# A change to a kernel

A Trainium2 kernel in raw Bass. Each change is traced through the code before it is run; then its result is given, and at the end why.

## The inputs

From the reference program:

~~~python
kernel_name = 'mk_adj_preln_d2_adj_r2_905e27'
~~~

The reference program's inputs, by name, type and shape:

~~~text
x: float32 [3327, 256]
adj: float32 [3327, 3327]
L0_gnn_W: float32 [256, 256]
L0_gnn_b: float32 [256]
L1_gnn_W1: float32 [256, 64]
L1_gnn_W2: float32 [64, 64]
L1_gnn_W3: float32 [256, 64]
L1_gnn_U1: float32 [2, 256, 256]
L1_gnn_U2: float32 [2, 256, 256]
L1_gnn_U3: float32 [2, 256, 256]
L1_gnn_gamma: float32 [256]
L1_gnn_beta: float32 [256]
~~~

## The kernel

This version passes the check below. Parts that the changes do not touch are left out, as marked.

~~~python
import concourse.bass as bass
from concourse.bass import OrderedEngineSet
from concourse import mybir
from contextlib import ExitStack
FP32 = mybir.dt.float32
BF16 = mybir.dt.bfloat16
FP16 = mybir.dt.float16
I32 = mybir.dt.int32
ALU = mybir.AluOpType
ACT = mybir.ActivationFunctionType
AX = mybir.AxisListType
P = 128
N = 3327
D = 256
DA = 64
DC = D // P
NT = (N + P - 1) // P
NP = NT * P
# ... lines 19 to 21 left out
DMA = 16
# ... lines 23 to 50 left out
FLIP_AT = (12, 14, 18, 21)
HALF_T = NT // 2
HALF_N = HALF_T * P
CHUNK = 512
# ... lines 55 to 62 left out
TEAMS = [(k, min(TEAM, NT - k)) for k in range(0, NT, TEAM)]
NTEAM = len(TEAMS)
TEAM_STARTS = [t0 for t0, _ in TEAMS]
FLIP_P = 4
P_GROUPS = [(k, min(FLIP_P, NT - k)) for k in range(0, NT, FLIP_P)]
NG = len(P_GROUPS)
def graph_layers(nc, x, adj, w0, b0, w1, w2, w3, u1, u2, u3, gamma, beta, out):
    ctx = ExitStack()
    with ctx:
        def sb(name, shape, dt=FP32):
            return ctx.enter_context(nc.sbuf_tensor(name, shape, dt))
        def sem(name):
            return ctx.enter_context(nc.semaphore(name))
        s_dram = nc.dram_tensor("s_scratch", [NT, P, NP], BF16, kind="Internal").ap()
        x1_dram = nc.dram_tensor("x1_scratch", [P, NT * D], FP32, kind="Internal").ap()
        xa_dram = nc.dram_tensor("xa_scratch", [NT, P, D], FP32, kind="Internal").ap()
# ... lines 79 to 88 stand in the diff
        expo = [expo_all[:, b, :] for b in range(2)]
        natural = [expo[b][:, 0:NP // 2].bitcast(BF16) for b in range(2)]
        window = sb("window", [P, NP + 8])
        scraps = sb("scraps", [P, NP], mybir.dt.uint8)
        terms = scraps[:, 0:N]
        flags_row = scraps[0:1, 0:4 * P].bitcast(FP32)
        probs_t = sb("probs_t", [P, NP])
        q_stage = sb("q_stage", [P, P])
        ident_bf = q_stage[:, 0:P // 2].bitcast(BF16)
        zeros_bf = q_stage[:, P // 2:P].bitcast(BF16)
        s_tile = [sb(f"s_tile{b}", [P, NT, P], BF16) for b in range(2)]
# ... lines 100 to 106 left out
        unused = turned[:, :].bitcast(mybir.dt.uint8)[:, 0:N]
        y_tile = sb("y_tile", [P, D])
        y_in = y_tile
        turned_team = [window[:, b * TEAM * D:(b + 1) * TEAM * D] for b in range(2)]
        q_team = [window[:, (2 * D + b * P) * TEAM:(2 * D + (b + 1) * P) * TEAM] for b in range(2)]
        w1_raw = ht[0][:, 0:DC * DA].rearrange("p (c a) -> p c a", c=DC)
        w2_raw = ht[1][0:DA, 0:DA]
        w1_turned = xfb[0:DA, 0:D]
        s_buf = [s_tile[0], s_tile[1]] + [home[:, c0:c0 + NP // 2].bitcast(BF16).rearrange("p (k q) -> p k q", k=NT)
                                          for home, c0 in ((probs_t, (DC + 1) * D), (window, 0))]
        w0_sb = probs_t[:, 0:DC * D].rearrange("p (c n) -> p c n", c=DC)
# ... lines 118 to 123 stand in the diff
        x1_homes = [(home.rearrange("p (t d) -> p t d", t=n), n) for home, n in (
            (expo[0][:, 0:13 * D], 13), (k_all[:, 1, 0:6 * D], 6), (k_all[:, 0, 2 * D:6 * D], 4), (late_home[:, 0:3 * D], 3))]
        x1_tiles = [home[:, i, :] for home, n in x1_homes for i in range(n)]
        ident = sb("ident", [P, P])
        ones_bf = sb("ones_bf", [P, 1], BF16)
        stats = sb("stats", [P, NT, 6])
        mean = sb("mean", [P, NT])
        var = sb("var", [P, NT])
        rstd = sb("rstd", [P, NT])
        row_n = sb("row_n", [P, NT])
        col_n = sb("col_n", [P, NT])
# ... lines 135 to 215 left out
        bank = [ctx.enter_context(nc.psum_tensor(f"bank{i}", [P, 512], FP32)) for i in range(4)]
        lg = [ctx.enter_context(nc.psum_tensor(f"lg{i}", [P, 2 * CHUNK], FP32)) for i in range(2)]
        flip_ps = bank[0:2]
        pv_ps = bank[2]
        s_ps = bank[3]
        conv_ps = [s_ps, lg[1]]
        x_in = [sem(f"x_in_{g}") for g in range(NTEAM)]
# ... lines 223 to 226 left out
        x1_stored = sem("x1_stored")
        xa_in = sem("xa_in")
        x1_in = sem("x1_in")
        out_done = sem("out_done")
        x_pad = sem("x_pad")
        consts_ready = sem("consts_ready")
        var_ready = sem("var_ready")
        std_ready = sem("std_ready")
        moments_x = sem("moments_x")
        deviations_x = sem("deviations_x")
        norm_x = sem("norm_x")
# ... lines 238 to 244 stand in the diff
        high_second = sem("high_second")
        low_second = sem("low_second")
        y_norm = sem("y_norm")
        y_moments = sem("y_moments")
        y_centred = sem("y_centred")
        gamma_in = sem("gamma_in")
        conv_done = sem("conv_done")
        conv_turned = sem("conv_turned")
        conv_turned_out = sem("conv_turned_out")
        proj_done = sem("proj_done")
        s_made = sem("s_made")
# ... lines 256 to 262 left out
        keys_out = sem("keys_out")
        team_stored = [sem(f"team_stored_{b}") for b in range(2)]
        queries_out = sem("queries_out")
        nat_in = [sem(f"nat_in_{n}") for n in range(2)]
# ... lines 267 to 283 left out
        s_in = [[sem(f"s_in_{n}_{b}") for b in range(2)] for n in range(2)]
        q_in = [[sem(f"q_in_{n}_{b}") for b in range(2)] for n in range(2)]
        xa_stored = [[sem(f"xa_stored_{n}_{b}") for b in range(2)] for n in range(2)]
# ... lines 287 to 290 left out
        fb_ready = [sem(f"fb_ready_{n}") for n in range(2)]
        fb_turned = [sem(f"fb_turned_{n}") for n in range(2)]
        lead_ready = sem("lead_ready")
        x_added = sem("x_added")
        lo_ready = [sem(f"lo_ready_{n}") for n in range(2)]
        logits_used = [sem(f"logits_used_{n}") for n in range(2)]
        p_flipped = [sem(f"p_flipped_{n}") for n in range(2)]
        xa_ready = [sem(f"xa_ready_{n}") for n in range(2)]
        y_out = [sem(f"y_out_{n}") for n in range(2)]
        y_done = [sem(f"y_done_{n}") for n in range(2)]
        qk_out = sem("qk_out")
# ... lines 302 to 307 stand in the diff
            (proj_out, 1),
            *[(xa_stored[n][b], DMA) for n in range(2) for b in range(2)],
            *[(y_stored[n], DMA) for n in range(2)],
            (q_stored[1], DMA),
            *[(s_done[n], 2) for n in range(2)],
            *[(fb_ready[n], 1) for n in range(2)],
            *[(fb_turned[n], 1) for n in range(2)],
            *[(lo_ready[n], 1) for n in range(2)],
            *[(logits_used[n], 2) for n in range(2)],
            *[(p_flipped[n], 1) for n in range(2)],
            *[(xa_ready[n], 2) for n in range(2)],
# ... lines 319 to 322 left out
        V, A, G, T = nc.vector, nc.scalar, nc.gpsimd, nc.tensor
# ... lines 324 to 331 left out
        def by_half(t0, n):
            pieces = []
            for h in range(2):
                k0, k1 = max(t0, HALF_T * h), min(t0 + n, HALF_T * (h + 1))
                if k0 < k1:
                    pieces.append((h, k0, k1))
            return pieces
        def stores_of(g):
            return sum(len(by_half(*TEAMS[f])) for f in range(g % 2, g, 2))
        def at(i, j):
            return i * 4 + j, i * 2 + j // 2, j % 2, i + j // 4, j % 4
        def convolve_all(eng, convolve):
            convolve(at(0, 0), at(0, 1), first=True)
            with eng.Fori(0, NT // 4) as i:
                for j in range(1, 5):
                    convolve(at(i, j), at(i, j + 1))
# ... lines 348 to 351 left out
        def tile4(buf, t, part):
            if isinstance(t, int):
                return buf[:, t, part, :]
            return buf[:, bass.ds(t, 1), part:part + 1, :].rearrange("p a q d -> p (a q d)")
        def dram_tile(buf, t):
            return buf[t] if isinstance(t, int) else buf[bass.ds(t, 1)].rearrange("a p n -> (a p) n")
        def flat(ap):
            return ap.rearrange("p a b -> p (a b)")
        block = ctx.enter_context(nc.Block())
        @block.sync
        def _(sp):
            def spread(v):
                return v.rearrange("(a n) -> a n", a=1).broadcast_to([P, D])
            for g, (t0, n) in enumerate(TEAMS):
                full = min(n, NT - 1 - t0)
                sp.dma_start(xcur[:, t0:t0 + full, :], x[t0 * P:(t0 + full) * P, :].rearrange("(t p) d -> p t d", p=P)).then_inc(
                    x_in[g], DMA)
            sp.wait_ge(x_pad, 1)
            sp.dma_start(xcur[0:TAIL, NT - 1, :], x[(NT - 1) * P:N, :]).then_inc(x_in[NTEAM - 1], DMA)
# ... lines 371 to 374 left out
            sp.dma_start(wqk[:, :, 1, :], w3.rearrange("(c p) n -> p c n", p=P)).then_inc(weights_in, DMA)
            def load_u(s):
                for j, u in enumerate((u1, u2, u3)):
                    sp.dma_start(u_sb[:, j, :, :], u[s].rearrange("(c p) n -> p c n", p=P)).then_inc(u_in[s], DMA)
            load_u(0)
            def store_s(tile):
                t, _, _, _, q = tile
                sp.wait_ge(s_made, t + 1)
                sp.dma_start(dram_tile(s_dram, t), flat(s_buf[q][:, :, :])).then_inc(s_stored[q], DMA)
            with sp.Fori(0, NT // 4) as i:
                for j in range(4):
# ... lines 386 to 393 stand in the diff
                    sp.dma_start(q_dram[0, k0:k1].rearrange("t d p -> d t p"),
                                 q_team[g % 2][DA * (1 - h):DA * (2 - h), (k0 - t0) * P:(k1 - t0) * P].rearrange(
                                     "d (t p) -> d t p", p=P)).then_inc(team_stored[g % 2], DMA)
            for q in range(4):
                sp.wait_ge(s_stored[q], DMA * ((NT + 3 - q) // 4 + 1))
            for s in range(2):
                def load_q(m, b):
                    for h in range(2):
                        sp.dma_start(q_tile[b][DA * h:DA * (h + 1), :], dram_tile(q_dram[s], tile_of(m, b))).then_inc(q_in[s][b], DMA)
                if s == 0:
                    for b in range(2):
                        sp.wait_ge(team_stored[b], DMA * stores_of(NTEAM + (NTEAM + b) % 2))
# ... lines 406 to 409 left out
                def load_s(t, m, b):
                    sp.wait_ge(s_done[s], t + 1)
                    sp.dma_start(flat(s_tile[b][:, :, :]), dram_tile(s_dram, tile_of(m, b))).then_inc(s_in[s][b], DMA)
                load_s(0, 0, 0)
                def load_first_result():
# ... lines 415 to 418 left out
                    for home, n in x1_homes:
                        sp.dma_start(flat(home), x1_dram[:, t0 * D:(t0 + n) * D]).then_inc(x1_in, DMA)
# ... lines 421 to 453 left out
                if s == 0:
# ... lines 455 to 458 left out
                    sp.dma_start(xcur[:, :, :], xa_dram.rearrange("t p d -> p t d")).then_inc(xa_in, DMA)
# ... lines 460 to 462 left out
            for half, (t0, t1) in enumerate(((HALVES[0]), (HALVES[1][0], NT - 1))):
                sp.wait_ge(y_norm, half + 1)
                sp.dma_start(out[t0 * P:t1 * P, :].rearrange("(t p) d -> p t d", p=P), y_all[:, t0:t1, :]).then_inc(out_done, DMA)
            sp.wait_ge(y_norm, 3)
            sp.dma_start(out[(NT - 1) * P:N, :], y_all[0:TAIL, NT - 1, :]).then_inc(out_done, DMA)
            sp.wait_ge(out_done, DMA * 3)
        @block.gpsimd
        def _(pool):
            for m in (ident, ident_bf):
                G.memset(m[:, :], 0.0)
            pool.drain()
            for m in (ident, ident_bf):
# ... lines 475 to 480 stand in the diff
                G.memset(ranks[:, rank:rank + 1], float(rank))
            for slot, (of_t, of_one, way) in enumerate(((0.0, 0.0, -1.0), (0.9, 0.0, 1.0), (0.0, CEILING, 1.0), (-0.1035, 0.0, -1.0))):
                G.memset(ends_t[:, slot:slot + 1], of_t)
                G.memset(ends_c[:, slot:slot + 1], of_one)
                G.memset(sides[:, slot:slot + 1], way)
            G.memset(odd[:, :], 0.0)
            G.memset(lead[:, :, :], 0.0)
            for b in range(2):
                G.memset(natural[b][:, N:NP], 0.0)
            G.memset(window[:, N:NP], 0.0)
            G.memset(window[:, NP:NP + 8], -1.0)
            pool.drain()
# ... lines 493 to 498 stand in the diff
                    pool.dma_start(natural[b][0:TAIL, 0:N], adj[(NT - 1) * P:N, :]).then_inc(nat_in[b], DMA)
                else:
                    pool.dma_start(natural[b][:, 0:N], adj[bass.ds(t * P, P), :]).then_inc(nat_in[b], DMA)
            pool.wait_ge(x_in[NTEAM - 2], DMA)
            for t in range(2):
                load_adj(t, 0, t)
# ... lines 505 to 511 stand in the diff
                    load_adj(i * 2 + b, i, b)
            for b in range(2):
                load_adj(NT - 2 + b, NT // 2 - 1, b)
# ... lines 515 to 523 stand in the diff
                pool.wait_ge(y_out[0], t + 2)
                G.tensor_tensor(y_tile[:, :], y_tile[:, :], tile3(xcur, tile_of(m, b)), ALU.add).then_inc(x_added, 1)
            tiles_loop(pool, low_parts)
            def twice(two):
                return two.rearrange("p (a d) -> p a d", a=1).broadcast_to([P, 2, 2])
            def pairs(four):
                return four.rearrange("p (a d) -> p a d", a=2)
            def first_bracket(t, m, b):
                pool.wait_ge(expo_ready[1], t + 1)
                ends, whole = lead[:, b, 8:12], found[:, b, 4:5]
                G.tensor_tensor(aims[:, :], found[:, b, 1:4:2], found[:, b, 6:7].broadcast_to([P, 2]), ALU.add)
                G.tensor_copy(lead[:, b, 4:7], found[:, b, 4:7])
                G.tensor_copy(scalar_points[:, 0:4:2], found[:, b, 0:4:2])
                G.tensor_scalar(ends, ends_t[:, :], whole, None, ALU.mult)
                G.tensor_scalar(span[:, :], found[:, b, 0:4:2], AIM[1] + GUARD, None, ALU.mult)
                pool.drain()
                G.tensor_tensor(ends, ends, ends_c[:, :], ALU.add)
                G.tensor_tensor(aims[:, :], aims[:, :], span[:, :], ALU.add)
                pool.drain()
                G.tensor_scalar(scalar_points[:, 1:4:2], aims[:, :], -1.0, None, ALU.mult)
                pool.drain()
                for r in range(2):
                    G.tensor_scalar(picked[:, r, 0:4], sides[:, :], scalar_points[:, 2 * r + 1:2 * r + 2], 0.0, ALU.mult, ALU.is_gt)
                    G.tensor_scalar(left_out[:, r, :], sides[:, :], scalar_points[:, 2 * r + 1:2 * r + 2], 0.0, ALU.mult, ALU.is_le)
                pool.drain()
                for r in range(2):
                    G.tensor_tensor(pairs(picked[:, r, 4:8]), pairs(picked[:, r, 0:4]), twice(scalar_points[:, 2 * r:2 * r + 2]), ALU.mult)
                for r in range(2):
                    G.tensor_tensor(ends, ends, left_out[:, r, :], ALU.mult)
                    pool.drain()
                    G.tensor_tensor(ends, ends, picked[:, r, 4:8], ALU.add)
                    pool.drain()
                G.tensor_tensor(span[:, :], lead[:, b, 10:12], lead[:, b, 8:10], ALU.subtract)
                pool.drain()
                G.tensor_copy(lead[:, b, 2:3], span[:, 1:2])
                G.tensor_tensor(lead[:, b, 1:2], span[:, 0:1], lead[:, b, 11:12], ALU.mult).then_inc(lead_ready, 1)
            def centre_result(t, m, b):
                pool.wait_ge(y_moments, t + 1)
                y = tile3(y_all, tile_of(m, b))
                G.tensor_tensor(y, y, mean[:, bass.ds(tile_of(m, b), 1)].broadcast_to([P, D]), ALU.add)
                pool.drain()
                G.tensor_tensor(y, y, gamma_sb, ALU.mult).then_inc(y_centred, 1)
# ... lines 566 to 573 left out
        @block.scalar
        def _(act):
            def deviation_x(g):
                t0, n = TEAMS[g]
                act.wait_ge(moments_x, g + 1)
                A.activation(rstd[:, t0:t0 + n], var[:, t0:t0 + n], ACT.Sqrt).then_inc(deviations_x, 1)
            deviation_x(0)
            for g, (t0, n) in enumerate(TEAMS):
                if g + 1 < NTEAM:
                    deviation_x(g + 1)
                act.wait_ge(norm_x, g + 1)
# ... lines 585 to 591 stand in the diff
                if g == 1:
                    act.wait_ge(s_stored[q], DMA * (c + 1))
                act.wait_ge(adj_flipped, t * NA + g + 9)
                A.activation(flat(s_buf[q][:, k0:k0 + n, :]), flip_ps[1][:, :].bitcast(BF16)[:, 0:n * P], ACT.Copy).then_inc(adj_moved_s, 1)
            def turned_out(t):
                act.wait_ge(conv_turned, t + 1)
                A.activation(flat(xt[:, :, :]), pv_ps[:, 0:D], ACT.Copy).then_inc(conv_turned_out, 1)
            def multiplied_weights():
                act.wait_ge(w1_flipped, 1)
                A.activation(w1_turned, pv_ps[0:DA, 0:D], ACT.Copy).then_inc(w1_moved, 1)
                act.wait_ge(w12_done, 1)
                for slot in (0, 2):
                    last = A.activation(wqk[:, :, slot, :], lg[1][:, CHUNK:CHUNK + DC * DA].rearrange("p (c a) -> p c a", c=DC), ACT.Copy)
                last.then_inc(w12_out, 1)
            def convolve(tile, after, first=False):
                t, _, b, _, _ = tile
                if not first:
                    turned_out(t - 1)
                if after is not None:
                    for g in range(1, NA, 2):
                        move_flipped(after, g)
                act.wait_ge(conv_done, t + 1)
                A.activation(y_tile[:, :], conv_ps[b][:, 0:D], ACT.Copy)
                A.activation(row_n[:, bass.ds(t, 1)], conv_ps[b][:, D:D + 1], ACT.Copy).then_inc(conv_out, 1)
                if first:
                    multiplied_weights()
            for g in range(1, NA, 2):
                move_flipped(at(0, 0), g)
            convolve_all(act, convolve)
            convolve(at(NT // 4, 1), None)
            turned_out(NT - 1)
            act.wait_ge(s_stored[3], DMA * (NT // 4 + 1))
            def query_key(t, m, b):
                k_rows, q_rows = slice(DA * b, DA * (b + 1)), slice(DA * (1 - b), DA * (2 - b))
                act.wait_ge(qk_step, t + 1)
                A.activation(k_all[k_rows, 1, bass.ds(m * P, P)], flip_ps[0][k_rows, 0:P], ACT.Copy)
                act.wait_ge(q_stored[1], DMA * (t + 1))
                A.activation(q_stage[q_rows, :], flip_ps[0][q_rows, 0:P], ACT.Copy).then_inc(qk_out, 1)
            def store_query(t, m, b):
                act.wait_ge(qk_out, t + 2)
                act.dma_start(dram_tile(q_dram[1], tile_of(m, b)), q_stage[DA * (1 - b):DA * (2 - b), :]).then_inc(q_stored[1], DMA)
            def deviation(g):
# ... lines 634 to 639 stand in the diff
                if g >= 2:
                    act.wait_ge(team_stored[g % 2], DMA * stores_of(g))
                for h, k0, k1 in by_half(t0, n):
                    rows, cols = slice(DA * (1 - h), DA * (2 - h)), slice((k0 - t0) * P, (k1 - t0) * P)
                    last = A.activation(q_team[g % 2][rows, cols], flip_ps[g % 2][rows, cols], ACT.Copy)
                last.then_inc(queries_out, 1)
            deviation(0)
            for g, (t0, n) in enumerate(TEAMS):
                if g + 1 < NTEAM:
                    deviation(g + 1)
                act.wait_ge(norm_ready, g + 1)
                for t in range(t0, t0 + n):
# ... lines 652 to 664 stand in the diff
                def exponentials(t, b):
                    act.wait_ge(logits_copied[s], t + 1)
                    A.activation(expo[b][:, 0:N], expo[b][:, 0:N], ACT.Exp, bias=neg_max[b],
                                 accum_out=total[b])
                    act.drain()
                    A.activation(first[:, :], total[b].bitcast(I32), ACT.Copy, scale=FIRST_T[s], bias=FIRST[s] * BITS)
                    A.activation(slack[b], total[b], ACT.Copy, scale=1.0 - NUCLEUS)
                    A.activation(target[b], total[b], ACT.Copy, scale=NUCLEUS)
                    act.drain()
                    A.activation(tried[b][0].bitcast(I32), centre[b], ACT.Identity, scale=FIRST_MEAN[s] * BITS,
                                 bias=first[:, :])
                    A.activation(bias[:, :], slack[b].bitcast(I32), ACT.Copy, scale=SCALAR_POWER[s],
                                 bias=SCALAR_POWER[s] * (SCALAR_AIM[s] * BITS - 256.0 * BITS))
                    act.drain()
                def refine(b, r):
# ... lines 680 to 684 left out
                    A.activation(neg_count[:, :], signs[:, :], ACT.Copy, scale=-0.5, bias=-N / 2.0 - GUARD)
# ... lines 686 to 697 left out
                def diffused(t, m, b):
# ... lines 699 to 702 left out
                    A.activation(xfb[:, 0:D], s_ps[:, 0:D], ACT.Copy, scale=row_inv[:, bass.ds(tile_of(m, b), 1)])
                    last = A.activation(xfb[:, D:2 * D], s_ps[:, 0:D] if s == 0 else s_ps[:, D:2 * D], ACT.Copy,
                                        scale=col_inv[:, bass.ds(tile_of(m, b), 1)])
                    if s == 0:
                        act.drain()
                        last = A.activation(tile4(both, tile_of(m, b), 0), xfb[:, :], ACT.Copy)
                    last.then_inc(fb_ready[s], 1)
                def step(t, m, b):
                    more = not (isinstance(t, int) and t >= NT - 2)
                    for g, (k0, n) in enumerate(P_GROUPS):
                        act.wait_ge(p_flipped[s], t * NG + g + 2)
                        A.activation(probs_t[:, k0 * P:(k0 + n) * P], flip_ps[g % 2][:, 0:n * P], ACT.Copy).then_inc(p_moved[s], 1)
# ... lines 715 to 723 left out
                    A.activation(ht[b][:, :], pv_ps[:, 0:D], ACT.Copy, scale=kept_inv[b]).then_inc(xa_ready[s], 1)
# ... lines 725 to 732 left out
                    A.activation(flat(xfbt[:, :, :]), flip_ps[1][:, :], ACT.Copy)
                    A.activation(flat(xt[:, :, :]), pv_ps[:, D:2 * D], ACT.Copy).then_inc(x_t_ready[s], 1)
# ... lines 735 to 741 left out
                    if s == 0:
                        act.wait_ge(y_stored[0], DMA * (t + 1))
                        A.activation(y_tile[:, :], pv_ps[:, 0:D], ACT.Copy).then_inc(y_out[0], 1)
                    else:
                        y, column = tile3(y_all, tile_of(m, b)), bass.ds(tile_of(m, b), 1)
                        A.activation(y, pv_ps[:, 0:D], ACT.Copy, accum_out=y_sum[:, :]).then_inc(y_out[1], 1)
                        act.drain()
                        A.activation(mean[:, column], y_sum[:, :], ACT.Copy, scale=-1.0 / D)
                        act.drain()
                        A.activation(turned[:, 0:D], y, ACT.Square, bias=mean[:, column], accum_out=var[:, column]).then_inc(y_moments, 1)
                for t in range(2):
                    exponentials(t, t)
                    for r in range(EVALS_SCALAR[s]):
                        refine(t, r)
                diffused(0, 0, 0)
                tiles_loop(act, step)
            act.wait_ge(var_ready, 2)
            A.activation(rstd[:, NT - 1:NT], rstd[:, NT - 1:NT], ACT.Sqrt).then_inc(std_ready, 1)
        @block.tensor
# ... lines 761 to 767 stand in the diff
                for c in range(DC):
                    last = T.transpose(pv_ps[:, c * P:(c + 1) * P], y_tile[:, c * P:(c + 1) * P], ident[:, :])
                last.then_inc(conv_turned, 1)
            def project(t):
                pe.wait_ge(conv_turned_out, t + 1)
                for c in range(DC):
                    last = T.matmul(pv_ps[:, D:2 * D], xt[:, c, :], w0_sb[:, c, :], start=(c == 0), stop=(c == DC - 1))
                last.then_inc(proj_done, 1)
            def multiply_weights():
                for c in range(DC):
                    last = T.transpose(pv_ps[0:DA, c * P:(c + 1) * P], w1_raw[:, c, :], ident[:, :])
                last.then_inc(w1_flipped, 1)
                pe.wait_ge(w1_moved, 1)
# ... lines 781 to 795 stand in the diff
                    last = T.transpose(view[:, k * P:(k + 1) * P], natural[b][:, (k0 + k) * P:(k0 + k + 1) * P], ident_bf[:, :])
                last.then_inc(adj_flipped, 1)
            def convolve(tile, after, first=False):
                t, _, b, _, q = tile
                pe.wait_ge(adj_moved_v, (t + 1) * (NA // 2) + 1)
                pe.wait_ge(adj_moved_s, (t + 1) * (NA // 2) + 1)
                for k in range(NT):
                    if first and k in TEAM_STARTS:
                        pe.wait_ge(low_first, TEAM_STARTS.index(k) + 1)
                    if not first and k == TURN_AT:
# ... lines 806 to 828 stand in the diff
            def query_key(b):
                for c in range(DC):
                    last = T.matmul(flip_ps[0][:, 0:P], flat(wqk[:, c, 1 - b:3 - b, :]), xt[:, c, :], start=(c == 0), stop=(c == DC - 1))
                last.then_inc(qk_step, 1)
            pe.wait_ge(w12_out, 1)
            for g, (t0, n) in enumerate(TEAMS):
                pe.wait_ge(tile_ready, t0 + n)
                if g >= 2:
                    pe.wait_ge(first_x, g - 1)
                for j in range(n):
                    for c in range(DC):
                        last = T.transpose(lg[g % 2][:, (c * n + j) * P:(c * n + j + 1) * P], xcur[:, t0 + j, c * P:(c + 1) * P],
# ... lines 841 to 843 left out
                if g >= 2:
                    pe.wait_ge(keys_out, g - 1)
                    pe.wait_ge(queries_out, g - 1)
                for h, k0, k1 in by_half(t0, n):
                    for c in range(DC):
                        last = T.matmul(flip_ps[g % 2][:, (k0 - t0) * P:(k1 - t0) * P], flat(wqk[:, c, 1 - h:3 - h, :]),
# ... lines 850 to 852 left out
            pe.wait_ge(queries_out, NTEAM)
            pe.wait_ge(low_second, NTEAM)
            for s in range(2):
                r0, r1 = DA * s, DA * (s + 1)
                def logits(t, b, uses, chunks):
                    pe.wait_ge(q_in[s][b], DMA * 2 * uses)
                    for c in chunks:
                        c0, w = LOGIT_CHUNKS[c]
                        pe.wait_ge(logits_used[s], t * NL + c + 1)
                        for h in range(2):
                            last = T.matmul(lg[c % 2][:, h * CHUNK:h * CHUNK + w], q_tile[b][DA * h:DA * (h + 1), :],
                                            k_all[DA * h:DA * (h + 1), s, c0:c0 + w], start=True, stop=True)
                        last.then_inc(logits_ready[s], 1)
                def turn_kept(t, b):
                    pe.wait_ge(xa_ready[s], t + 3)
                    for c in range(DC):
                        last = T.transpose(pv_ps[:, D + c * P:D + (c + 1) * P], ht[b][:, c * P:(c + 1) * P], ident[:, :])
                    last.then_inc(x_turned[s], 1)
# ... lines 871 to 882 stand in the diff
                    more = not (isinstance(t, int) and t >= NT - 2)
                    if more:
                        logits(t + 2, b, m + 2, LOGITS_EARLY)
                    pe.wait_ge(probs_ready[s], t + 1)
                    for g, (k0, n) in enumerate(P_GROUPS):
                        if g >= 2:
                            pe.wait_ge(p_moved[s], t * NG + g - 1)
                        for k in range(n):
                            last = T.transpose(flip_ps[g % 2][:, k * P:(k + 1) * P],
                                               window[:, (k0 + k) * P:(k0 + k + 1) * P], ident[:, :])
                        last.then_inc(p_flipped[s], 1)
# ... lines 894 to 896 left out
                    for g, (k0, n) in enumerate(P_GROUPS):
                        if g >= NG - 2:
                            pe.wait_ge(p_moved[s], t * NG + g + 1)
                        for k in range(k0, k0 + n):
                            last = T.matmul(pv_ps[:, 0:D], probs_t[:, k * P:(k + 1) * P], xcur[:, k, :], start=(k == 0),
# ... lines 902 to 904 left out
                    for c in range(2 * DC):
                        last = T.transpose(flip_ps[1][:, c * P:(c + 1) * P], xfb[:, c * P:(c + 1) * P], ident[:, :])
# ... lines 907 to 914 left out
                    if s == 1:
                        pe.wait_ge(y_loaded[1], DMA * (t + 1))
                        T.matmul(pv_ps[:, 0:D], ident[:, :], y_in[:, :], start=True, stop=False)
                    for j, turned_part in enumerate((xfbt[:, 0:DC, :], xfbt[:, DC:2 * DC, :], xt[:, :, :])):
                        for c in range(DC):
                            last = T.matmul(pv_ps[:, 0:D], turned_part[:, c, :], u_sb[:, j, c, :], start=(s == 0 and j == 0 and c == 0),
# ... lines 921 to 934 left out
        def _(dve):
            for slots, count in free_slots:
                dve.sem_inc(slots, count)
            V.memset(xcur[:, NT - 1, :], 0.0).then_inc(x_pad, 1)
            def over_tiles(row, n):
                return row.rearrange("p (a d) -> p a d", a=1).broadcast_to([P, n, D])
            def moments_of(src, g):
                t0, n = TEAMS[g]
                cols = slice(t0, t0 + n)
                for t in range(t0, t0 + n):
                    V.bn_stats(stats[:, t, :], src[:, t, :])
                dve.drain()
                V.tensor_tensor(mean[:, cols], stats[:, cols, 1], stats[:, cols, 4], ALU.add)
                V.tensor_tensor(rstd[:, cols], stats[:, cols, 1], stats[:, cols, 4], ALU.subtract)
# ... lines 949 to 956 left out
            def input_moments(g):
                dve.wait_ge(x_in[g], DMA * (2 if g == NTEAM - 1 else 1))
                moments_of(xcur, g).then_inc(moments_x, 1)
# ... lines 960 to 968 left out
            for g in range(NTEAM):
                if g + 1 < NTEAM:
                    input_moments(g + 1)
                input_normaliser(g)
            dve.drain()
            dve.wait_ge(consts_ready, 1)
            dve.wait_ge(weights_in, DMA * 5)
            def move_flipped(tile, g):
                t, _, _, c, q = tile
                k0, n = ADJ_GROUPS[g]
                if g == 0:
# ... lines 980 to 985 stand in the diff
                                            in1=pv_ps[:, D:2 * D], op0=ALU.mult, op1=ALU.add).then_inc(proj_out, 1)
            def with_loops(tile):
                t, _, _, _, q = tile
                dve.wait_ge(conv_done, t + 1)
                V.tensor_tensor(tile3(s_buf[q], t), tile3(s_buf[q], t), ident_bf[:, :], ALU.add).then_inc(s_made, 1)
            def convolve(tile, after, first=False):
                if not first:
# ... lines 993 to 1001 stand in the diff
            V.tensor_copy(col_n[:, :], lg[0][:, 0:NT])
            dve.drain()
            V.tensor_copy(deg_inv[:, :], col_n[:, :])
            dve.drain()
            V.tensor_tensor(deg_inv[:, NT - 1:NT], deg_inv[:, NT - 1:NT], ident[:, P - 1:P], ALU.add)
            dve.drain()
            V.reciprocal(deg_inv[:, :], deg_inv[:, :])
            V.tensor_scalar(real_row[:, :], ident[:, P - 1:P], -1.0, 1.0, ALU.mult, ALU.add)
            dve.drain()
            def inverse_sums():
# ... lines 1012 to 1016 left out
            def result_moments(g):
                t0, n = TEAMS[g]
                for t in range(t0, t0 + n):
                    V.scalar_tensor_tensor(out=x1_all[:, t, :], in0=x1_all[:, t, :], scalar=deg_inv[:, t:t + 1], in1=xcur[:, t, :],
                                           op0=ALU.mult, op1=ALU.add)
                dve.drain()
                moments_of(x1_all, g).then_inc(moments, 1)
# ... lines 1024 to 1030 left out
            def keys(g):
                t0, n = TEAMS[g]
                dve.wait_ge(projected, g + 1)
                for h, k0, k1 in by_half(t0, n):
                    rows = slice(DA * h, DA * (h + 1))
                    last = V.tensor_scalar(k_all[rows, 0, (k0 - HALF_T * h) * P:(k1 - HALF_T * h) * P],
                                           flip_ps[g % 2][rows, (k0 - t0) * P:(k1 - t0) * P], 1.0, None, ALU.mult, ALU.add,
                                           accum_out=rest[rows, g:g + 1])
                last.then_inc(keys_out, 1)
            V.memset(rest[:, 0:NTEAM], 0.0)
            dve.drain()
            result_moments(0)
            for g in range(NTEAM):
                if g == 1:
                    with_loops(at(NT // 4, 1))
                    projected_out(NT - 1)
                    dve.drain()
# ... lines 1048 to 1056 stand in the diff
            keys(NTEAM - 1)
            dve.drain()
            def exps(b, c0, c1):
                if isinstance(b, int):
                    return expo_all[:, b, c0:c1]
                return expo_all[:, bass.ds(b, 1), c0:c1].rearrange("p a n -> p (a n)")
            def exps_of_halves(b, c0, c1):
                halves = expo_all[:, :, :].rearrange("p a (h n) -> p a h n", h=2)
                if isinstance(b, int):
                    return halves[:, b, :, c0:c1]
                return halves[:, bass.ds(b, 1), :, c0:c1].rearrange("p a h n -> p (a h) n")
# ... lines 1068 to 1077 left out
            for s in range(2):
                def copy_logits(t, b, chunks):
                    for c in chunks:
                        c0, w = LOGIT_CHUNKS[c]
                        dve.wait_ge(logits_ready[s], t * NL + c + 1)
                        V.tensor_scalar(exps_of_halves(b, c0, c0 + w),
                                             lg[c % 2][:, :].rearrange("p (h n) -> p h n", h=2)[:, :, 0:w], 1.0, None, ALU.mult, ALU.max,
# ... lines 1085 to 1090 left out
                    V.tensor_scalar(of_two(centre_all, b), exps(b, N, N + 1), top[:, :], MEAN_LEAST, ALU.subtract, ALU.max)
# ... lines 1092 to 1101 left out
                def interpolate():
                    V.tensor_tensor(reach[:, :], bracket[:, 2:4], bracket[:, 0:2], ALU.subtract)
# ... lines 1104 to 1110 left out
                def evaluate(b):
# ... lines 1112 to 1114 left out
                    if s == 0:
                        V.scalar_tensor_tensor(out=weight[:, :], in0=under[:, :].bitcast(I32), scalar=float(UNDER_LEAST),
                                               in1=goal.bitcast(I32), op0=ALU.max, op1=ALU.subtract)
# ... lines 1118 to 1122 left out
                    V.tensor_tensor(point[:, 1:2], under[:, :], goal, ALU.subtract)
# ... lines 1124 to 1182 left out
                def rank(b):
# ... lines 1184 to 1207 left out
                    V.scalar_tensor_tensor(out=astray[:, :], in0=past[:, 0:1], scalar=1.0, in1=past[:, picks - 1:picks],
                                           op0=ALU.add, op1=ALU.subtract)
# ... lines 1210 to 1271 left out
                def step(t, m, b):
# ... lines 1273 to 1311 left out
                    with dve.If(dve.snap(left) < 1):
                        dve.nop()
                    with dve.Else():
# ... lines 1315 to 1332 left out
                        with dve.While(left):
# ... lines 1334 to 1349 left out
                            V.scalar_tensor_tensor(out=window[:, 0:N], in0=window[:, 0:N], scalar=0.0, in1=exps(b, 0, N),
                                                   op0=ALU.max, op1=ALU.subtract, accum_out=kept[:, :])
# ... lines 1352 to 1358 left out
                if s == 0:
                    V.tensor_reduce(out=k_sums[:, :], in_=rest[:, 0:NTEAM], axis=AX.X, op=ALU.add)
                else:
                    dve.wait_ge(qk_out, NT + 1)
                    V.tensor_reduce(out=k_sums[:, :], in_=k_all[:, 1, 0:HALF_N - 1], axis=AX.X, op=ALU.add)
                    dve.drain()
                    V.tensor_tensor(k_sums[0:DA, :], k_sums[0:DA, :], k_all[0:DA, 1, HALF_N - 1:HALF_N], ALU.add)
# ... lines 1366 to 1368 left out
                V.tensor_scalar(k_all[DA:P, s, HALF_N - 1:HALF_N], k_sums[DA:P, :], k_other[DA:P, :], 1.0 / N, ALU.add,
# ... lines 1370 to 1389 left out
            def finish(t):
                return V.scalar_tensor_tensor(out=y_all[:, t, :], in0=y_all[:, t, :], scalar=rstd[:, t:t + 1], in1=x1_tiles[t],
# ... lines 1392 to 1398 left out
            V.tensor_scalar(y_all[:, NT - 1, :], y_all[:, NT - 1, :], mean[:, NT - 1:NT], None, ALU.add)
            dve.drain()
            V.tensor_tensor(y_all[:, NT - 1, :], y_all[:, NT - 1, :], gamma_sb, ALU.mult)
# ... lines 1402 to 1421 left out
~~~

## The check

Each version is built for the chip and then run in the instruction-level simulator with its race detector on. The run must end, and the outputs must be finite and agree with the reference within bounds. A version can fail by a data race, a semaphore race, a deadlock, NaN or inf, wrong values, a read of memory that it has not written, or a refusal by the build. The simulator fills memory that was never written with NaN and refuses most reads of bytes that still belong to an earlier tile. The race detector takes semaphore waits and drains, with what follows from them, as order. Queue order serves between TensorE's matmuls and transposes, except in the row-tile case below; on another engine it does not order a compute instruction's write after an earlier compute instruction's read, whatever the distance. It also counts as data races, when nothing orders them, two engines on one PSUM bank and 32-partition quadrant, reads included; two matmuls from different row tiles of one tiling mode into one bank and quadrant; and two Pool instructions in which different Q7 cores both read or both write the same 16 partitions, the cores being counted from each operand's start partition. A wait on an engine's compute instruction covers its earlier compute instructions. Most reads of SBUF or PSUM bytes last written under another tensor's name are refused, padding included.

## Change 1, to the kernel above

~~~diff
--- before.py
+++ after.py
@@ -79,10 +79,10 @@
         q_dram = nc.dram_tensor("q_scratch", [2, NT, DA, P], FP32, kind="Internal").ap()
         y_dram = nc.dram_tensor("y_scratch", [NT, P, D], FP32, kind="Internal").ap()
         xcur = sb("xcur", [P, NT, D])
-        parts = sb("parts", [P, NT, 2, D], FP16)
+        parts = sb("parts", [P, NT, 2 * D + 2], FP16)
         both = sb("both", [P, NT, 2, 2 * D], FP16)
         k_all = sb("k_t", [P, 2, HALF_N])
-        y_all = parts[:, :, :, :].rearrange("p t a d -> p (t a d)").bitcast(FP32).rearrange("p (t d) -> p t d", t=NT)
+        y_all = parts[:, :, :].rearrange("p t a -> p (t a)").bitcast(FP32).rearrange("p (t d) -> p t d", t=NT)[:, :, 0:D]
         x1_all = both[:, 0:NT // 2, :, :].rearrange("p t a d -> p (t a d)").bitcast(FP32).rearrange(
             "p (t d) -> p t d", t=NT)
         expo_all = sb("expo", [P, 2, NP])
@@ -118,6 +118,7 @@
         b0_sb = probs_t[:, DC * D:(DC + 1) * D]
         wqk = sb("wqk", [P, DC, 3, DA])
         u_sb = sb("u_sb", [P, 3, DC, D])
+        col_acc = k_all[:, 1, :].bitcast(BF16)
         gamma_sb = k_all[:, 0, 0:D]
         beta_sb = k_all[:, 0, D:2 * D]
         late_home = s_tile[0][:, :, :].rearrange("p k q -> p (k q)").bitcast(FP32)
@@ -238,7 +239,7 @@
         high_first = sem("high_first")
         low_first = sem("low_first")
         cols_done = sem("cols_done")
-        x1_ready = sem("x1_ready")
+        col_added = sem("col_added")
         moments = sem("moments")
         deviations = sem("deviations")
         norm_ready = sem("norm_ready")
@@ -302,6 +303,7 @@
         free_slots = [
             *[(s_stored[n], DMA) for n in range(4)],
             (adj_flipped, 8),
+            (col_added, 2),
             (adj_moved_v, 1),
             (adj_moved_s, 1),
             (conv_out, 1),
@@ -386,8 +388,6 @@
                     store_s(at(i, j))
             for j in range(NT % 4):
                 store_s(at(NT // 4, j))
-            sp.wait_ge(x1_ready, 1)
-            sp.dma_start(x1_dram, flat(x1_all)).then_inc(x1_stored, DMA)
             for g, (t0, n) in enumerate(TEAMS):
                 sp.wait_ge(queries_out, g + 1)
                 for h, k0, k1 in by_half(t0, n):
@@ -475,6 +475,7 @@
                 G.affine_select(out=m[:, :], in_=m[:, :], compare_op=ALU.not_equal, fill=1.0, base=0,
                                 pattern=[[-1, P]], channel_multiplier=1)
             G.memset(ones_bf[:, :], 1.0)
+            G.memset(parts[:, :, 2 * D:2 * D + 2], 1.0)
             G.memset(zeros_bf[:, :], 0.0)
             G.memset(ceiling[:, :], CEILING)
             for rank in range(8):
@@ -493,6 +494,7 @@
             pool.nop().then_inc(consts_ready, 1)
             def load_adj(t, m, b):
                 pool.wait_ge(adj_flipped, (t - 1) * NA + 8)
+                pool.wait_ge(col_added, t + 1)
                 if is_last(t):
                     G.memset(natural[b][:, :], 0.0)
                     pool.drain()
@@ -505,7 +507,7 @@
             for g, (t0, n) in enumerate(TEAMS):
                 pool.wait_ge(high_first, g + 1)
                 for t in range(t0, t0 + n):
-                    last = G.tensor_tensor(parts[:, t, 1, :], x1_all[:, t, :], parts[:, t, 0, :], ALU.subtract)
+                    last = G.tensor_tensor(parts[:, t, D:2 * D], x1_all[:, t, :], parts[:, t, 0:D], ALU.subtract)
                 last.then_inc(low_first, 1)
             with pool.Fori(1, NT // 2 - 1) as i:
                 for b in range(2):
@@ -515,9 +517,9 @@
             for g, (t0, n) in enumerate(TEAMS):
                 pool.wait_ge(high_second, g + 1)
                 for t in range(t0, t0 + n):
-                    last = G.tensor_tensor(parts[:, t, 1, :], xcur[:, t, :], parts[:, t, 0, :], ALU.subtract)
+                    last = G.tensor_tensor(parts[:, t, D:2 * D], xcur[:, t, :], parts[:, t, 0:D], ALU.subtract)
                 last.then_inc(low_second, 1)
-            pool.wait_ge(x1_stored, DMA)
+            pool.wait_ge(x1_stored, DMA * NTEAM)
             def low_parts(t, m, b):
                 pool.wait_ge(fb_ready[0], t + 2)
                 G.tensor_tensor(tile4(both, tile_of(m, b), 1), xfb[:, :], tile4(both, tile_of(m, b), 0), ALU.subtract).then_inc(lo_ready[0], 1)
@@ -585,7 +587,7 @@
                 for t in range(t0, t0 + n):
                     A.activation(x1_all[:, t, :], xcur[:, t, :], ACT.Relu, scale=rstd[:, t:t + 1], bias=mean[:, t:t + 1])
                 act.drain()
-                A.activation(parts[:, t0:t0 + n, 0, :], x1_all[:, t0:t0 + n, :], ACT.Copy).then_inc(high_first, 1)
+                A.activation(parts[:, t0:t0 + n, 0:D], x1_all[:, t0:t0 + n, :], ACT.Copy).then_inc(high_first, 1)
             def move_flipped(tile, g):
                 t, _, _, c, q = tile
                 k0, n = ADJ_GROUPS[g]
@@ -634,6 +636,7 @@
                 t0, n = TEAMS[g]
                 act.wait_ge(moments, g + 1)
                 A.activation(rstd[:, t0:t0 + n], var[:, t0:t0 + n], ACT.Sqrt).then_inc(deviations, 1)
+                act.dma_start(x1_dram[:, t0 * D:(t0 + n) * D], flat(x1_all[:, t0:t0 + n, :])).then_inc(x1_stored, DMA)
             def queries(g):
                 t0, n = TEAMS[g]
                 act.wait_ge(projected, g + 1)
@@ -652,13 +655,13 @@
                     A.activation(xcur[:, t, :], x1_all[:, t, :], ACT.Relu, scale=rstd[:, t:t + 1], bias=mean[:, t:t + 1]).then_inc(
                         tile_ready, 1)
                 act.drain()
-                A.activation(parts[:, t0:t0 + n, 0, :], xcur[:, t0:t0 + n, :], ACT.Copy).then_inc(high_second, 1)
+                A.activation(parts[:, t0:t0 + n, 0:D], xcur[:, t0:t0 + n, :], ACT.Copy).then_inc(high_second, 1)
                 act.wait_ge(first_turned, g + 1)
                 A.activation(turned_team[g % 2][:, 0:n * D], lg[g % 2][:, 0:n * D], ACT.Copy).then_inc(first_x, 1)
                 if g > 0:
                     queries(g - 1)
             queries(NTEAM - 1)
-            act.wait_ge(x1_stored, DMA)
+            act.wait_ge(x1_stored, DMA * NTEAM)
             for s in range(2):
                 act.drain()
                 r0, r1 = DA * s, DA * (s + 1)
@@ -761,7 +764,6 @@
         def _(pe):
             pe.wait_ge(consts_ready, 1)
             pe.wait_ge(weights_in, DMA * 5)
-            T.matmul(lg[0][:, 0:NT], zeros_bf[:, :], zeros_bf[:, 0:NT], start=True, stop=True)
             def turn_convolved(t):
                 pe.wait_ge(conv_out, t + 2)
                 pe.wait_ge(proj_out, t + 1)
@@ -781,15 +783,17 @@
                 for c in range(DC):
                     last = T.matmul(lg[1][:, CHUNK + c * DA:CHUNK + (c + 1) * DA], w1_turned[:, c * P:(c + 1) * P], w2_raw, start=True, stop=True)
                 last.then_inc(w12_done, 1)
-            def count_columns(tile):
-                _, m, b, _, _ = tile
-                pe.wait_ge(nat_in[b], DMA * (m + 1))
+            def count_columns():
+                pe.wait_ge(col_added, NT + 2)
                 for k in range(NT):
-                    T.matmul(lg[0][:, k:k + 1], natural[b][:, k * P:(k + 1) * P], ones_bf[:, :], start=False, stop=True,
-                             skip_group_check=True)
+                    last = T.matmul(lg[0][:, k:k + 1], col_acc[:, k * P:(k + 1) * P], ones_bf[:, :], start=True, stop=True,
+                                    skip_group_check=True)
+                last.then_inc(cols_done, 1)
             def flip(tile, g):
-                t, _, b, _, _ = tile
+                t, m, b, _, _ = tile
                 k0, n = ADJ_GROUPS[g]
+                if g == 0:
+                    pe.wait_ge(nat_in[b], DMA * (m + 1))
                 pe.wait_ge(adj_moved_s if g % 2 else adj_moved_v, t * (NA // 2) + g // 2 + 1)
                 view = flip_ps[g % 2][:, :].bitcast(BF16)
                 for k in range(n):
@@ -806,23 +810,18 @@
                         turn_convolved(t - 1)
                     if not first and k == PROJECT_AT:
                         project(t - 1)
-                    if after is not None and k == FLIP_AT[0]:
-                        count_columns(after)
                     if after is not None and k in FLIP_AT:
                         flip(after, FLIP_AT.index(k))
-                    for part in range(2):
-                        T.matmul(conv_ps[b][:, 0:D], s_buf[q][:, k, :], parts[:, k, part, :], start=(k == 0 and part == 0),
-                                 stop=(k == NT - 1 and part == 1), skip_group_check=True)
-                    last = T.matmul(conv_ps[b][:, D:D + 1], s_buf[q][:, k, :], ones_bf[:, :], start=False, stop=(k == NT - 1),
-                                    skip_group_check=True)
+                    T.matmul(conv_ps[b][:, 0:D], s_buf[q][:, k, :], parts[:, k, 0:D], start=(k == 0), stop=False, skip_group_check=True)
+                    last = T.matmul(conv_ps[b][:, 0:D + 1], s_buf[q][:, k, :], parts[:, k, D:2 * D + 1], start=False,
+                                    stop=(k == NT - 1), skip_group_check=True)
                 last.then_inc(conv_done, 1)
                 if first:
                     multiply_weights()
-            count_columns(at(0, 0))
             for g in range(NA):
                 flip(at(0, 0), g)
             convolve_all(pe, convolve)
-            T.matmul(lg[0][:, 0:NT], zeros_bf[:, :], zeros_bf[:, 0:NT], start=False, stop=True, skip_group_check=True).then_inc(cols_done, 1)
+            count_columns()
             convolve(at(NT // 4, 1), None)
             turn_convolved(NT - 1)
             project(NT - 1)
@@ -871,12 +870,13 @@
                 def diffuse(t, b, uses, kept=None):
                     pe.wait_ge(s_in[s][b], DMA * uses)
                     pe.wait_ge(fb_ready[s], t + 1)
-                    width, src = (D, parts) if s == 0 else (2 * D, both)
+                    width = D if s == 0 else 2 * D
                     for k in range(NT):
                         if kept is not None and k == KEPT_AT:
                             turn_kept(*kept)
                         for part in range(2):
-                            last = T.matmul(s_ps[:, 0:width], s_tile[b][:, k, :], src[:, k, part, :],
+                            moving = parts[:, k, part * D:(part + 1) * D] if s == 0 else both[:, k, part, :]
+                            last = T.matmul(s_ps[:, 0:width], s_tile[b][:, k, :], moving,
                                             start=(k == 0 and part == 0), stop=(k == NT - 1 and part == 1))
                     last.then_inc(s_done[s], 1)
                 def step(t, m, b):
@@ -980,6 +980,11 @@
                     dve.wait_ge(s_stored[q], DMA * (c + 1))
                 dve.wait_ge(adj_flipped, t * NA + g + 9)
                 V.tensor_copy(flat(s_buf[q][:, k0:k0 + n, :]), flip_ps[0][:, :].bitcast(BF16)[:, 0:n * P]).then_inc(adj_moved_v, 1)
+            def add_columns(tile):
+                _, m, b, _, _ = tile
+                dve.drain()
+                dve.wait_ge(nat_in[b], DMA * (m + 1))
+                V.tensor_tensor(col_acc, col_acc, natural[b][:, :], ALU.add).then_inc(col_added, 1)
             def projected_out(t):
                 dve.wait_ge(proj_done, t + 1)
                 V.scalar_tensor_tensor(out=tile3(x1_all, t), in0=b0_sb[:, :], scalar=row_n[:, bass.ds(t, 1)],
@@ -993,9 +998,13 @@
                     projected_out(tile[0] - 1)
                 for g in range(0, NA, 2):
                     move_flipped(after, g)
+                    if g == 0:
+                        add_columns(after)
                 with_loops(tile)
+            V.memset(col_acc, 0.0)
             for g in range(0, NA, 2):
                 move_flipped(at(0, 0), g)
+            add_columns(at(0, 0))
             convolve_all(dve, convolve)
             projected_out(NT - 2)
             dve.wait_ge(cols_done, 1)
@@ -1048,9 +1057,6 @@
                     inverse_sums()
                 if g + 1 < NTEAM:
                     result_moments(g + 1)
-                    if g + 2 == NTEAM:
-                        dve.drain()
-                        dve.nop().then_inc(x1_ready, 1)
                 normaliser(g)
                 if g > 0:
                     keys(g - 1)
~~~

### Trace

1. The hunks, in the diff's order.
 - `parts` becomes `[P, NT, 2*D+2]` FP16, and `y_all` becomes a 257-word-pitch view cut to `0:D`.
 - `col_acc` is a BF16 view of `k_all[:, 1, :]`.
 - `x1_ready` is replaced by `col_added`, seeded with 2.
 - SP loses the single x1 store.
 - Pool sets the two extra columns of `parts` to 1.0, `load_adj` gains a `col_added` wait, the low parts use new indices, and the `x1_stored` wait becomes `DMA * NTEAM`.
 - ACT uses the new indices, stores x1 per team in `deviation`, and waits for the larger total.
 - PE counts columns once from `col_acc` into `lg[0]`, `flip` waits on `nat_in`, `convolve` folds the row count into the low matmul, and `diffuse` is re-indexed.
 - DVE clears `col_acc` and adds each natural tile.

2. Shapes. N = 3327, so NT = 26, NP = 3328, HALF_N = 1664. A `parts` row is 26·514 = 13364 FP16 = 6682 words = 26·257, so the `y_all` rearrange divides exactly. Row t covers FP16 elements 514t to 514t+511, leaving the ones alone. `k_all[:, 1, :]` holds 1664 words = 3328 BF16 = NP, equal to `natural[b]`. Growth is 104 bytes per partition; the total cannot be formed because allocations are left out.

3. Does the non-contiguous `y_all` break `tile3`? Its body is left out. `tile4` already merges size-1 dimensions whose strides do not chain (1024 and 512 in `both`), and DMAs take `y_all[:, t0:t1, :]` as three dimensions. The visible uses stay legal.

4. Ones column. `G.memset(parts[:, :, 2 * D:2 * D + 2], 1.0)` precedes a `pool.drain()` and then `pool.nop().then_inc(consts_ready, 1)`; PE begins with `pe.wait_ge(consts_ready, 1)`. ACT writes `0:D` and Pool `D:2*D`, so nothing overwrites it before the convolutions end.

5. Convolution in PSUM. At k=0 the high matmul has `start=True` on columns 0:256. The PSUM page of the Trainium skill states that this clears the bits of the whole 2 KiB bank, so column 256 is clear. The low matmul on `0:D + 1` then adds to 0:256 and overwrites column 256, which later trips add to. It streams 257 columns, at most 512, inside bank 3 or the first bank of `lg[1]`. At k=25 `stop=True`, then `conv_done`. Column D again holds the row count ACT reads.

6. Are all tiles added exactly once? `add_columns(at(0, 0))` covers t=0. `convolve_all` starts with (0, after 1); its Fori has NT//4 = 6 trips with j=1..4, ending at i=5, j=4: t=24, after t=25 (m=12, b=1). Additions: 26, and with the seed `col_added` reaches 28. `pe.wait_ge(col_added, NT + 2)` asks for 28, reached only by the last addition.

7. Order on DVE. `V.memset(col_acc, 0.0)` is followed by two moves and the `dve.drain()` in `add_columns`. Each later in-place add has its own drain ahead, covering both the read after write and the write after read. Both inputs start at partition 0.

8. Natural tiles. Load t waits `(t - 1) * NA + 8` with NA = 4 and `t + 1`: t=0 needs 4 and 1, t=1 needs 8 and 2, both seeded; t=2 needs 12 and 3, meaning tile 0 is flipped and added. A middle load, t=12, needs 52 (tiles 0 to 10 flipped) and 13 (tile 10 added), the same buffer. For t=25, col_added ≥ 26 means tile 23 is added, so `G.memset(natural[b]...)` follows its readers. The add reads NP columns: column 3327 is zero from Pool before `consts_ready`, or from the last tile's memset and drain. DVE and PE both wait `nat_in[b] >= DMA * (m + 1)`; later flip groups follow in PE order.

9. Could the new waits close a cycle? At DVE's trip (24, 25) it needs projection 23, which PE issues inside convolve 24, then flip (25,0), also in convolve 24, then `nat_in`, whose load depends on tile 23. PE finishes convolve 24 with DVE's moves, which do not depend on `count_columns`. PE then waits for 28, given before DVE's `with_loops(24)`. DVE's `projected_out(24)` needs `project(24)`, which PE issues after `count_columns` in convolve 25. No edge runs back.

10. Column counts. Each `col_acc` entry sums 26 BF16 values; for 0/1 adjacency it is at most 26 and exact in BF16. The input generator is not printed. `lg[0][:, k:k + 1]` receives 26 single-matmul groups; clearing bits leaves earlier columns' data intact. Convolve 25 uses `lg[1]`, other banks. DVE copies after `cols_done`, and team transposes into `lg[0]` wait `tile_ready`, which follows DVE's moments.

11. Later owners of `k_all[:, 1]`. ACT's `query_key` writes follow `qk_step` from later PE instructions, which covers the PE column reads; DVE's adds precede those reads by `col_added`. The bytes belong to the same tensor.

12. x1 stores. In `result_moments` the x1 writes are followed by `dve.drain()` and moments that raise `moments`. `deviation(g)` waits `moments >= g + 1` before its DMA, so team g is complete; team 6 comes after `projected_out(NT - 1)` at g=1. The `both` overwrites by ACT and Pool come after `x1_stored >= DMA * NTEAM`, seven stores of 16 = 112. The DMA page of the Trainium skill warns that a partial count on a shared semaphore proves nothing, but only the full total is awaited in the printed lines.

13. Who orders the reload of `x1_dram` on SP? The waits just before it are left out. SP's later `s_done[0]` waits, in `load_s` calls that are left out, depend on PE having seen `fb_ready[0]`, which ACT raises after all stores, so they likely order it.

14. Weighing: steps 5 to 12 close on counted values. The riskiest new access is the in-place `col_acc` add with its read of `natural[b]`, closed by `dve.drain()`, the `nat_in` wait and `pool.wait_ge(col_added, t + 1)`. Residual doubt lies in the unformable space total and a builder precision check. The forecast is a pass.

Verdict before the run: it passes the check (chance of passing: 83 in 100).

### Result

The version failed with a data race.

~~~text
PsumBankConflict: PSUM bank conflict (core 0): Activation READ(bank1) and the earlier DVE READ(bank1) both use PSUM bank 1, partitions 64-95, and nothing orders them: the earlier instruction is DVE instruction #336 and engine Activation is only synchronized with DVE instructions through #334.
Prior Instruction I-4360 : DVE TensorScalarPtr out=[dt.float32@k_t_set+212992:[[3328, 64], [1, 384]], dt.float32@rest_set+8195:[[128, 64], [1, 1]]] in=[dt.float32@bank1_set+32896:[[512, 64], [1, 384]], 1] op0=AluOpType.mult reverse0=False op1=AluOpType.add reverse1=False apply_transpose=False is_tensor_scalar_addr=False is_scalar_tensor_tensor=False is_tensor_tensor_scan=False negate_second_output=False  update:S[keys_out]++1
Current Instruction I-1021 : ACT Activation wait:S[team_stored_1]>=16 out=[dt.float32@window_set+216064:[[3336, 64], [1, 128]]] in=[dt.float32@bank1_set+32768:[[512, 64], [1, 128]], 0, 1, 0] func=ActivationFunctionType.Copy 
~~~

## Trying a fix

The message names Activation's read of bank1 in `queries` and DVE #336's in `keys`; ACT is synchronized only through #334. With NT = 26, team 3 holds tiles 12 to 15 and crosses HALF_T = 13. `keys(3)` reads rows 64 to 127, 384 columns; `queries(3)` reads the same rows, 128 columns. Other teams use disjoint rows. Before, SP waited for `x1_ready`, raised by DVE at g=5, after `keys(3)` at g=4, then issued team stores. `queries(3)` waited for team 1's store, `team_stored_1 >= 16`, so it followed `keys(3)`. Removing that SP wait set the race off. A repair can supply the order directly: `keys_out >= 4` before `queries(3)`. Waiting in `queries` keeps the per-team stores; restoring `x1_ready` would undo them. No other printed team straddles.

~~~diff
--- before.py
+++ after.py
@@ -641,4 +641,6 @@
                 t0, n = TEAMS[g]
                 act.wait_ge(projected, g + 1)
+                if len(by_half(t0, n)) > 1:
+                    act.wait_ge(keys_out, g + 1)
                 if g >= 2:
                     act.wait_ge(team_stored[g % 2], DMA * stores_of(g))
~~~

`keys_out` has no printed seed, and PE's `g - 1` wait fits one increment per team, so 4 covers both reads of `keys(3)`. No cycle appears: `keys(3)` needs `projected` at 4 and `normaliser(4)`, whose deviation ACT has already issued. PE rewrites bank1 only after `queries_out` reaches 4. The remaining risk is another order that `x1_ready` supplied, or a left-out wait on `x1_stored` at the reload. A pass is likelier. Chance of passing: 80 in 100.

The patched version passed the check.

The run confirms that `keys_out >= 4` orders the pair and that no further fault shows; the patched version was not run on a chip. The value of `TEAM` is in lines left out, but the message's 128 and 384 columns on either side of `HALF_T` give one tile, 12, and three tiles, 13 to 15, hence a team of four. It cures the fault and adds order only in team 3, where it also covers rows 0 to 63, the other colliding pair. It gives up the overlap of those reads, which the old chain excluded too. "restoring `x1_ready` would undo them" is false: SP could await that semaphore again while ACT keeps the per-team stores.

## Why change 1 failed

The deciding rule is in the check and in the PSUM page of the Trainium skill, which agree: two engines may not access one bank and quadrant at once, reads and disjoint columns included. Before the change, the x1 barrier on SP, passed on through `team_stored`, protected these lines. That page measures ScalarE-read with VectorE-read as `PSUM_COLLISION`, mostly with wrong data, so on a chip the failing version could raise that error and read wrong values whenever the reads overlap (not run).

The trace in hindsight. Step 1 recorded the hunk as "SP loses the single x1 store" and dropped the wait that left with it. Its line that `x1_ready` is replaced by `col_added` also hid the loss: the diff adds no wait on `col_added` to SP, so nothing takes over that order. Step 12 then checked only that the new stores follow their writers and that all seven are awaited. No step asked what else `sp.wait_ge(x1_ready, 1)` had been ordering.

The printed code showed where to look: the SP team loop follows that wait, and `queries(g)` for g ≥ 2 waits on `team_stored`. `by_half` returns two pieces for exactly the team in which the row slices of `keys` and `queries` coincide.

Step 14's "steps 5 to 12 close" therefore ranked only the added accesses; the PSUM reads of `keys` against `queries` were never visited. The counts in steps 6, 8 and 12 hold on recount.

To carry over. When a change deletes a semaphore wait along with the transfer it guarded, follow every later increment on that queue to its waiters. Check which pairs of accesses were ordered only through it, such as accesses to the same bytes of which one is a write, and accesses by two engines to one PSUM bank and quadrant, where two reads count as well.
